# A change to a kernel

A Trainium2 kernel in Tile for eight cores. Each change is traced through the code before it is run; then its result is given, and at the end why.

## The inputs

From the reference program:

~~~python
kernel_name = 'mk_adaln_d2_jaxref_r4_b434e5'
~~~

The reference program's inputs, by name, type and shape, before any split over the cores:

~~~text
L0_attn_hidden_states: bfloat16 [4, 1024, 256]
L0_attn_Wq: bfloat16 [256, 256]
L0_attn_Wk_down: bfloat16 [64, 256]
L0_attn_Wv_down: bfloat16 [64, 256]
L0_attn_q_to_latent: bfloat16 [16, 16, 64]
L0_attn_v_up: bfloat16 [16, 64, 16]
L0_attn_Wout: bfloat16 [256, 256]
L0_ffn_Wr: bfloat16 [256, 16]
L0_ffn_br: bfloat16 [16]
L0_ffn_W1: bfloat16 [16, 256, 256]
L0_ffn_b1: bfloat16 [16, 256]
L0_ffn_g1: bfloat16 [16, 256]
L0_ffn_be1: bfloat16 [16, 256]
L0_ffn_W2: bfloat16 [16, 256, 256]
L0_ffn_b2: bfloat16 [16, 256]
L0_c: bfloat16 [4, 256]
L0_wmod: bfloat16 [256, 1536]
L1_attn_w_qkv: bfloat16 [768, 256]
L1_attn_w_proj: bfloat16 [256, 256]
L1_attn_b_proj: bfloat16 [256]
L1_attn_w_dwc: bfloat16 [256, 3]
L1_attn_b_dwc: bfloat16 [256]
L1_ffn_router_w: bfloat16 [256, 8]
L1_ffn_router_b: bfloat16 [8]
L1_ffn_expert_w: bfloat16 [8, 256, 256]
L1_ffn_expert_b: bfloat16 [8, 256]
L1_c: bfloat16 [4, 256]
L1_wmod: bfloat16 [256, 1536]
~~~

## The kernel

This version passes the check below. Parts that the changes do not touch are left out, as marked.

~~~python
import contextlib
import numpy as np
import ml_dtypes
import concourse.bass as bass
from concourse import mybir
from concourse.kernels.custom_comms.mesh import tile_mesh_allgather_device
BF = mybir.dt.bfloat16
F32 = mybir.dt.float32
I32 = mybir.dt.int32
ACTF = mybir.ActivationFunctionType
ALU = mybir.AluOpType
AX = mybir.AxisListType
# ... lines 13 to 37 left out
        for hq in range(4):
# ... lines 39 to 41 left out
def kernel(tc, ins, outs):
    nc = tc.nc
    out = outs[0]
    V, A, G, PE, SY = nc.vector, nc.scalar, nc.gpsimd, nc.tensor, nc.sync
# ... lines 46 to 52 left out
    with contextlib.ExitStack() as es:
        W = es.enter_context(tc.tile_pool(name="w", bufs=1))
        S = es.enter_context(tc.tile_pool(name="s", bufs=3))
        PS = es.enter_context(tc.tile_pool(name="ps", bufs=2, space=bass.MemoryType.PSUM))
        def pbig():
            return PS.tile([128, 2, 512], F32, name="pbig", tag="big", bufs=2)
        def pmid(name="pmid"):
            return PS.tile([128, 512], F32, name=name, tag="mid", bufs=2)
        def pacc(name="pacc"):
            return PS.tile([128, 512], F32, name=name, tag="acc", bufs=2)
        def bfv(ps):
            return ps.bitcast(BF)
# ... lines 65 to 74 left out
        A.dma_start(out=com[:, 0:456], in_=com_d[:, 0:456])
        load_wmod(A, 0, 0, 512)
        ident = com[:, 0:128]
        upper = com[:, 128:256]
        hmask = com[:, 256:264]
        iota1 = com[:, 264:328]
        ones = com[:, 328:456]
        denp = com[:, 456:584].rearrange("p (q x) -> p q x", q=4)
        bcsel = com[:, 584:1096].rearrange("p (q x) -> p q x", q=4)
        hid = ins["L0_attn_hidden_states"][0].rearrange("(j t c p) e -> c t p j e", t=2, c=2, p=64)
        xo = W.tile([128, 4, 256], BF, name="xo")
# ... lines 86 to 92 left out
        A.dma_start(out=wk_nat[0:64, :], in_=ins["L0_attn_Wk_down"][:, :])
        A.dma_start(out=wk_nat[64:128, :], in_=ins["L0_attn_Wk_down"][:, :])
        wq_nat = W.tile([128, 2, 256], BF, name="wq_nat")
        A.dma_start(out=wq_nat[:], in_=ins["L0_attn_Wq"][:, :].rearrange("(c p) e -> p c e", p=128))
        q2l = W.tile([128, 2, 64], BF, name="q2l")
        A.dma_start(out=q2l[:], in_=ins["L0_attn_q_to_latent"][:, :, :].rearrange("(c h) d l -> (h d) c l", c=2))
# ... lines 99 to 104 left out
        wout_nat = W.tile([128, 2, 256], BF, name="wout_nat")
        SY.dma_start(out=wout_nat[:], in_=ins["L0_attn_Wout"][:, :].rearrange("(c p) e -> p c e", p=128))
        wr = W.tile([128, 2, 16], BF, name="wr")
        SY.dma_start(out=wr[:], in_=ins["L0_ffn_Wr"][:, :].rearrange("(c p) e -> p c e", p=128))
        brow = W.tile([128, 16], BF, name="brow")
# ... lines 110 to 130 left out
        wp_nat = W.tile([128, 2, 256], BF, name="wp_nat")
        SY.dma_start(out=wp_nat[:], in_=ins["L1_attn_w_proj"][:, :].rearrange("(c p) e -> p c e", p=128))
        bprow = W.tile([1, 256], BF, name="bprow")
        SY.dma_start(out=bprow[:], in_=ins["L1_attn_b_proj"][:].unsqueeze(0))
# ... lines 135 to 141 left out
        SY.dma_start(out=rbrow[:], in_=ins["L1_ffn_router_b"][:].unsqueeze(0))
# ... lines 143 to 151 left out
        G.memset(mhalf[:], -0.5)
        sel16 = W.tile([128, 16, 64], BF, name="sel16")
        iotaE = W.tile([128, 64, 16], BF, name="iotaE")
        def layernorm(xs, n, tag):
            st = S.tile([128, n, 6], F32, name="st" + tag, tag="st%d" % n)
            mv = S.tile([128, n, 2], F32, name="mv" + tag, tag="mv%d" % n)
            rs = S.tile([128, n], F32, name="rs" + tag, tag="rs%d" % n)
            for i, x in enumerate(xs):
                V.bn_stats(out=st[:, i, :], in_=x)
                V.bn_aggr(out=mv[:, i, :], in_=st[:, i, :])
            V.tensor_scalar(out=rs[:], in0=mv[:, :, 1], scalar1=1e-5, scalar2=None, op0=ALU.add)
            G.tensor_tensor(out=rs[:], in0=rs[:], in1=mhalf[:, 0:n], op=ALU.pow)
            return mv, rs
        def norm_apply(dst, x, mv, rs, i):
            V.tensor_scalar(out=dst, in0=x, scalar1=mv[:, i, 0:1], scalar2=rs[:, i:i + 1], op0=ALU.subtract, op1=ALU.mult)
        mods = W.tile([128, 2, 6, 2], F32, name="mods")
        sc = W.tile([128, 2, 2], BF, name="sc")
        gmod = W.tile([128, 2, 2, 2], F32, name="gmod")
        gbc = W.tile([128, 2, 256], F32, name="gbc")
        def silu_c(ly):
            th = S.tile([128, 2], F32, name="th")
            A.activation(out=th[:], in_=cT[:, ly, :], func=ACTF.Tanh, scale=0.5)
            V.tensor_scalar(out=th[:], in0=th[:], scalar1=1.0, scalar2=0.5, op0=ALU.add, op1=ALU.mult)
            V.tensor_tensor(out=sc[:, ly, :], in0=th[:], in1=cT[:, ly, :], op=ALU.mult)
        def mod_cols(ly, ks):
            pm = pmid("modp")
            for k in ks:
                for cc in range(2):
                    col = 2 * k + cc
                    for kc in range(2):
                        PE.matmul(pm[:, col:col + 1], lhsT=wmod[:, ly, kc, col * 128:(col + 1) * 128],
                                  rhs=sc[:, ly, kc:kc + 1], start=(kc == 0), stop=(kc == 1))
            k0 = ks[0]
            V.tensor_copy(out=mods[:, ly, k0:k0 + len(ks), :].rearrange("p a b -> p (a b)"), in_=pm[:, 2 * k0:2 * (k0 + len(ks))])
# ... lines 186 to 192 stand in the diff
            V.tensor_scalar(out=sg[:], in0=src, scalar1=0.0, scalar2=2.0, op0=ALU.is_ge, op1=ALU.mult)
# ... lines 194 to 212 stand in the diff
        AT = AT_cm.__enter__()
        hT = AT.tile([128, 2, 8, 2, 64], BF, name="hT")
        def ln0(j):
            mv, rs = layernorm([xo[:, j, :], xt[:, j, :]], 2, "a")
            pt_ = pmid("tp")
            tv = bfv(pt_)[:, 0:512].rearrange("p (c o x) -> p c o x", c=2, o=2)
            for o, src in enumerate((xo, xt)):
                xn = S.tile([128, 256], BF, name="xn0", bufs=4)
                norm_apply(xn[:], src[:, j, :], mv, rs, o)
                for cc in range(2):
                    PE.transpose(tv[:, cc, o, :], xn[:, cc * 128:(cc + 1) * 128], ident)
            for cc in range(2):
                A.activation(out=hT[:, cc, 2 * j:2 * j + 2, :, :].rearrange("p a o x -> p o a x"),
                             in_=tv[:, cc].rearrange("p o (a x) -> p o a x", a=2),
                             func=ACTF.Identity, scale=mods[:, 0, 1, cc:cc + 1], bias=mods[:, 0, 0, cc:cc + 1])
        ln0(0)
        bd = AT.tile([128, 2, 8, 64], BF, name="bd", tag="bdwos")
        for hc in range(2):
            G.tensor_tensor(out=bd[:, hc], in0=q2l[:, hc:hc + 1, :].to_broadcast([128, 8, 64]),
                            in1=hmask.unsqueeze(2).to_broadcast([128, 8, 64]), op=ALU.mult)
        wkT = AT.tile([128, 2, 128], BF, name="wkT")
        pk = pmid("pk")
        for cc in range(2):
            PE.transpose(bfv(pk)[:, cc * 128:(cc + 1) * 128], wk_nat[:, cc * 128:(cc + 1) * 128], ident)
        V.tensor_scalar(out=wkT[:], in0=bfv(pk)[:, 0:256].rearrange("p (a b) -> p a b", a=2), scalar1=0.125,
                        scalar2=None, op0=ALU.mult)
        wql = AT.tile([128, 2, 1024], BF, name="wql", tag="wqlpw")
        for hc in range(2):
            pw = pbig()
            for cc in range(2):
                PE.matmul(pw[:, cc, :], lhsT=wq_nat[:, hc, cc * 128:(cc + 1) * 128], rhs=bd[:, hc].rearrange("p a b -> p (a b)"),
                          start=True, stop=True)
                if cc == 0:
                    A.copy(out=wql[:, cc, hc * 512:(hc + 1) * 512], in_=pw[:, cc, :])
                else:
                    V.tensor_copy(out=wql[:, cc, hc * 512:(hc + 1) * 512], in_=pw[:, cc, :])
        wv = AT.tile([128, 2, 256], BF, name="wv")
        pv = pmid("pv")
        for cc in range(2):
            PE.matmul(pv[:, cc * 256:(cc + 1) * 256], lhsT=wv_nat[:, cc * 128:(cc + 1) * 128],
                      rhs=vup[:].rearrange("p a b -> p (a b)"), start=True, stop=True)
        A.copy(out=wv[:].rearrange("p a b -> p (a b)"), in_=pv[:])
        for j in range(1, 4):
            ln0(j)
        kT = AT.tile([128, 8, 128], BF, name="kT")
        qT = AT.tile([128, 8, 512], BF, name="qT")
        vv = AT.tile([128, 8, 16, 32], BF, name="vv")
        G.memset(vv[:, :, :, 16:32], 0.0)
        def make_k(half):
            pk2 = pmid("pk2")
            for cc in range(2):
                PE.matmul(pk2[:], lhsT=wkT[:, cc, :], rhs=hT[:, cc, 4 * half:4 * half + 4].rearrange("p a b c -> p (a b c)"),
                          start=(cc == 0), stop=(cc == 1))
            V.tensor_copy(out=kT[:, 4 * half:4 * half + 4, :].rearrange("p a b -> p (a b)"), in_=pk2[:])
        def make_q(hp, eng):
            pq = pmid("pq")
            for cc in range(2):
                PE.matmul(pq[:].rearrange("p (a b) -> p a b", a=8), lhsT=wql[:, cc, hp * 128:(hp + 1) * 128],
                          rhs=hT[:, cc, :, 0, :], start=(cc == 0), stop=(cc == 1))
            if eng is A:
                A.copy(out=qT[:, hp, :], in_=pq[:])
            else:
                V.tensor_copy(out=qT[:, hp, :], in_=pq[:])
        def make_v(k, eng):
            pvv = pmid("pvv")
            for kk in range(2):
                for cc in range(2):
                    PE.matmul(pvv[:, kk * 256:(kk + 1) * 256], lhsT=hT[:, cc, k + kk].rearrange("p a b -> p (a b)"),
                              rhs=wv[:, cc, :], start=(cc == 0), stop=(cc == 1))
            o_ = vv[:, k:k + 2, :, 0:16]
            i_ = pvv[:].rearrange("p (k a b) -> p k a b", k=2, a=16)
            if eng is A:
# ... lines 285 to 343 stand in the diff
                    for k in blocks:
                        items.append((hp, k, 64 if k == nb - 1 else 128))
                chunks, cur, used = [], [], 0
                for it in items:
                    if used + it[2] > 512:
                        chunks.append(cur)
                        cur, used = [], 0
# ... lines 351 to 358 stand in the diff
                        for hh in range(2):
                            PE.matmul(st[:, hh, n:n + w_], lhsT=kT[64 * hh:64 * hh + 64, k, :],
                                      rhs=qT[64 * hh:64 * hh + 64, 2 * q + hp, 128 * j + 128 - w_:128 * j + 128],
                                      start=True, stop=True)
                        place[(hp, k)] = pos + n
                        n += w_
                    last_exp[0] = A.activation(out=pt_[:, :, pos:pos + n], in_=st[:, :, 0:n], func=ACTF.Exp)
                    for hp, k, w_ in ch:
                        if k == nb - 1:
                            o_ = place[(hp, nb - 2)]
                            wv_ = pt_[:, :, o_:o_ + 256].rearrange("p a (w x) -> p a w x", x=128)[:, :, :, 0:64]
# ... lines 370 to 431 stand in the diff
            PE.matmul(pcs[:, 16:32], lhsT=upper, rhs=sel[:, 1, :], start=False, stop=True)
            dd = S.tile([128, 2], F32, name="dd", bufs=2)
            V.tensor_tensor(out=dd[:], in0=m8[:, :, 0], in1=m8[:, :, 1], op=ALU.subtract)
            tau = S.tile([128, 2], F32, name="tau", bufs=2)
            A.activation(out=tau[:], in_=dd[:], func=ACTF.Tanh, scale=0.5)
            V.scalar_tensor_tensor(out=pmv[:, g], in0=pcs[:, 0:32].rearrange("p (t e) -> p t e", t=2), scalar=1.0, in1=sel[:],
                                   op0=ALU.add, op1=ALU.mult)
            Pm = F.tile([128, 2, 64, 16], BF, name="Pm", bufs=1)
# ... lines 440 to 445 stand in the diff
                    pg = pmid("pg")
                    for t in range(2):
                        PE.matmul(pg[:], lhsT=xn2[:, t, cc * 128:(cc + 1) * 128],
                                  rhs=Pm[:, t, :, 8 * half:8 * half + 8].rearrange("p s e -> p e s"), start=(t == 0), stop=(t == 1))
                    src = pg[:].rearrange("p (a b) -> p a b", a=8)
                    if g == 0 or cc == 0:
                        V.tensor_scalar(out=xg[:, cc, 8 * half:8 * half + 8, :], in0=src, scalar1=mods[:, 0, 4, cc:cc + 1],
                                        scalar2=mods[:, 0, 3, cc:cc + 1], op0=ALU.mult, op1=ALU.add)
# ... lines 454 to 459 stand in the diff
                ph = pmid("ph")
                for q in range(2):
                    for ei in range(2):
                        e = 4 * p2 + 2 * q + ei
                        o_ = ph[64 * ei:64 * ei + 64, q * 256:(q + 1) * 256]
                        PE.matmul(o_, lhsT=sel16[:, e, :], rhs=b12[:, 0, :], start=True, stop=False, tile_position=(0, 64 * ei))
                        for cc in range(2):
                            PE.matmul(o_, lhsT=xg[:, cc, e, :], rhs=w1[:, cc, e, :], start=False, stop=(cc == 1),
                                      tile_position=(0, 64 * ei))
                mv, rs = layernorm([ph[:, 0:256], ph[:, 256:512]], 2, "c")
                for q in range(2):
# ... lines 471 to 476 stand in the diff
                V.tensor_scalar(out=w2g[:], in0=tau[:], scalar1=-0.5, scalar2=0.5, op0=ALU.mult, op1=ALU.add)
                eq1 = S.tile([128, 2, 16], F32, name="eq1", bufs=2)
                V.tensor_tensor(out=eq1[:], in0=lg[:], in1=m8[:, :, 0:1].to_broadcast([128, 2, 16]), op=ALU.is_ge)
                V.tensor_tensor(out=eq1[:], in0=eq1[:], in1=tau[:].unsqueeze(2).to_broadcast([128, 2, 16]), op=ALU.mult)
                wgt = S.tile([128, 2, 16], BF, name="wgt", bufs=2)
                wgf = S.tile([128, 2, 16], F32, name="wgf", bufs=2)
                V.tensor_tensor(out=wgf[:], in0=sel[:], in1=w2g[:].unsqueeze(2).to_broadcast([128, 2, 16]), op=ALU.mult)
                V.tensor_tensor(out=wgt[:], in0=wgf[:], in1=eq1[:], op=ALU.add)
            for t in range(2):
                V.tensor_tensor(out=Pw[:, t], in0=Pm[:, t], in1=wgt[:, t:t + 1, :].to_broadcast([128, 64, 16]), op=ALU.mult)
            PT = F.tile([128, 8, 2, 128], BF, name="PT", bufs=2)
            for hf in range(2):
                ptp = pmid("ptp")
                for pr in range(4):
                    for t in range(2):
                        o_ = (pr * 2 + t) * 128
# ... lines 493 to 500 stand in the diff
                pzz = pbig()
                pz = pzz[:, 0, :]
                pzv = pz.rearrange("p (q c x) -> p q c x", q=2, c=2)
                for q in range(2):
                    p_ = 2 * p2 + q
                    for cc in range(2):
                        PE.matmul(pzv[:, q, cc, :], lhsT=b12[:, 2, cc * 128:(cc + 1) * 128],
                                  rhs=sel16[:, 2 * p_:2 * p_ + 2, :].rearrange("p a b -> p (a b)"), start=True, stop=False)
                        PE.matmul(pzv[:, q, cc, :], lhsT=z[:, p_, cc * 128:(cc + 1) * 128], rhs=dr[:, p_, :], start=False, stop=True)
                a = S.tile([128, 2, 2, 2, 64], BF, name="a")
                gl = A.activation(out=a[:].rearrange("p q c e x -> p (q c e x)"), in_=pz, func=ACTF.Gelu)
                after(gl, first_dep)
                for q in range(2):
                    for ei in range(2):
                        e = 4 * p2 + 2 * q + ei
                        o_ = pzz[64 * ei:64 * ei + 64, 1, q * 256:(q + 1) * 256]
                        PE.matmul(o_, lhsT=sel16[:, e, :], rhs=b12[:, 1, :], start=True, stop=False, tile_position=(0, 64 * ei))
                        for cc in range(2):
                            PE.matmul(o_, lhsT=a[:, q, cc, ei, :], rhs=w2[:, cc, e, :], start=False, stop=(cc == 1),
                                      tile_position=(0, 64 * ei))
                ye = S.tile([128, 2, 256], BF, name="ye")
                yef = ye[:].rearrange("p a b -> p (a b)")
                if p2 % 2 == 0 and g == 0:
                    V.tensor_copy(out=yef, in_=pzz[:, 1, :])
                else:
                    A.copy(out=yef, in_=pzz[:, 1, :])
                for q in range(2):
                    for t in range(2):
                        PE.matmul(ya[:, t * 256:(t + 1) * 256], lhsT=PT[:, 2 * p2 + q, t, :], rhs=ye[:, q, :],
                                  start=(p2 == 0 and q == 0 and t == 0), stop=(p2 == 3 and q == 1), skip_group_check=True)
            tmp = S.tile([128, 2, 256], F32, name="ytmp", bufs=2)
# ... lines 532 to 565 stand in the diff
            pbp = pmid("pbp")
            for oc in range(2):
                PE.matmul(pbp[:, oc:oc + 1], lhsT=bprow[:, oc * 128:(oc + 1) * 128], rhs=ones[0:1, 0:1], start=True, stop=True)
# ... lines 569 to 575 stand in the diff
                    PE.matmul(pbb[:, oc * 128:(oc + 1) * 128], lhsT=bdb[:, cc, :], rhs=wpT[:, cc, oc * 128:(oc + 1) * 128],
# ... lines 577 to 590 stand in the diff
        hh1 = F2.tile([128, 2, 512], BF, name="hh1")
        for g in range(2):
            mv, rs = layernorm([x2[:, 2 * g, :], x2[:, 2 * g + 1, :]], 2, "d")
            ptx = pmid("ptx")
            tv = bfv(ptx)[:, 0:512].rearrange("p (c x) -> p c x", c=2)
            for t in range(2):
                xn = S2.tile([128, 256], BF, name="xn3")
                norm_apply(xn[:], x2[:, 2 * g + t, :], mv, rs, t)
                for cc in range(2):
                    PE.transpose(tv[:, cc, 128 * t:128 * t + 128], xn[:, cc * 128:(cc + 1) * 128], ident)
            for cc in range(2):
                A.activation(out=hh1[:, cc, 256 * g:256 * g + 256], in_=tv[:, cc, :], func=ACTF.Identity,
                             scale=mods[:, 1, 1, cc:cc + 1], bias=mods[:, 1, 0, cc:cc + 1])
        halo = F2.tile([128, 2, 2, 8], BF, name="halo")
        V.tensor_copy(out=halo[:], in_=hh1[:].rearrange("p c (w x) -> p c x w", x=64)[:, :, 0:64:63, :])
        halos = F2.tile([128, 8, 32], BF, name="halos")
        tile_mesh_allgather_device(tc, halos[:], halo[:].rearrange("p a b c -> p (a b c)"), "R p f -> S p R f", replica_groups=GROUPS)
        kvp = pacc("kvp")
        for j in range(4):
            pkv = pmid("pkv")
# ... lines 611 to 613 left out
            V.tensor_scalar(out=r[:], in0=pkv[:, 0:256], scalar1=0.0, scalar2=1e-6, op0=ALU.max, op1=ALU.add)
            r2 = S2.tile([128, 256], F32, name="rk2", tag="f256b")
            A.activation(out=r2[:], in_=r[:], func=ACTF.Square)
            k3 = S2.tile([128, 256], F32, name="k3", tag="f256c")
            V.tensor_tensor(out=k3[:], in0=r[:], in1=r2[:], op=ALU.mult)
            ks = S.tile([128, 16], F32, name="ks")
            V.tensor_reduce(out=ks[:], in_=k3[:].rearrange("p (a b) -> p a b", a=16), axis=AX.X, op=ALU.add)
            kr = S.tile([128, 16], F32, name="kr")
            V.reciprocal(out=kr[:], in_=ks[:])
            kn = S2.tile([128, 16, 16], BF, name="kn")
            V.tensor_tensor(out=kn[:], in0=k3[:].rearrange("p (a b) -> p a b", a=16),
                            in1=kr[:].unsqueeze(2).to_broadcast([128, 16, 16]), op=ALU.mult)
            v1 = F2.tile([128, 16, 17], BF, name="v1", bufs=4)
            G.memset(v1[:, :, 16:17], 1.0)
            A.copy(out=v1[:, :, 0:16], in_=pkv[:, 256:512].rearrange("p (a b) -> p a b", a=16))
            for hc in range(2):
                PE.matmul(kvp[:, hc * 136:hc * 136 + 136], lhsT=kn[:, hc * 8:hc * 8 + 8, :].rearrange("p a b -> p (a b)"),
                          rhs=v1[:, hc * 8:hc * 8 + 8, :].rearrange("p a b -> p (a b)"),
                          start=(hc == 0 and j == 0), stop=(j == 3), skip_group_check=True)
        kvm = F2.tile([128, 2, 8, 17], F32, name="kvm")
        V.tensor_tensor(out=kvm[:], in0=kvp[:, 0:272].rearrange("p (h a b) -> p h a b", h=2, a=8),
                        in1=hmask.unsqueeze(1).unsqueeze(3).to_broadcast([128, 2, 8, 17]), op=ALU.mult)
        kvc = F2.tile([128, 2, 17], F32, name="kvc")
        V.tensor_reduce(out=kvc[:], in_=kvm[:].rearrange("p h a b -> p h b a"), axis=AX.X, op=ALU.add)
        kvs = F2.tile([128, 8, 34], F32, name="kvs")
        tile_mesh_allgather_device(tc, kvs[:], kvc[:].rearrange("p a b -> p (a b)"), "R p f -> S p R f", replica_groups=GROUPS)
        r3 = F2.tile([128, 2, 528], BF, name="r3")
        for oc in range(2):
            pq = pmid("pq1")
            for cc in range(2):
                PE.matmul(pq[:], lhsT=wqT[:, cc, oc * 128:(oc + 1) * 128], rhs=hh1[:, cc, :], start=(cc == 0), stop=(cc == 1))
            r = S2.tile([128, 512], F32, name="r", tag="f512a", bufs=2)
            V.tensor_scalar(out=r[:], in0=pq[:], scalar1=0.0, scalar2=1e-6, op0=ALU.max, op1=ALU.add)
            r2 = S2.tile([128, 512], F32, name="r2", tag="f512b", bufs=2)
            A.activation(out=r2[:], in_=r[:], func=ACTF.Square)
            V.tensor_tensor(out=r3[:, oc, 0:512], in0=r[:], in1=r2[:], op=ALU.mult)
        hx = F2.tile([128, 2, 16], BF, name="hx")
        V.tensor_copy(out=hx[:].rearrange("p a b -> p (a b)"), in_=halos[:, bass.ds(vpeer, 1), :].rearrange("p a b -> p (a b)"))
        pqx = pmid("pqx")
        for oc in range(2):
# ... lines 654 to 657 left out
        V.tensor_scalar(out=rx[:], in0=pqx[:, 0:32].rearrange("p (a b) -> p a b", a=2), scalar1=0.0, scalar2=1e-6,
                        op0=ALU.max, op1=ALU.add)
        rx2 = S.tile([128, 2, 16], F32, name="rx2")
        V.tensor_tensor(out=rx2[:], in0=rx[:], in1=rx[:], op=ALU.mult)
        V.tensor_tensor(out=r3[:, :, 512:528], in0=rx[:], in1=rx2[:], op=ALU.mult)
        kvt = F2.tile([128, 2, 17], F32, name="kvt")
        V.tensor_tensor(out=kvt[:].rearrange("p a b -> p (a b)"), in0=kvc[:].rearrange("p a b -> p (a b)"),
                        in1=kvs[:, bass.ds(vpeer, 1), :].rearrange("p a b -> p (a b)"), op=ALU.add)
        kvb = F2.tile([128, 2, 8, 17], BF, name="kvb")
        V.tensor_scalar(out=kvt[:, :, 16], in0=kvt[:, :, 16], scalar1=1e-6, scalar2=None, op0=ALU.add)
        V.tensor_tensor(out=kvb[:], in0=kvt[:].unsqueeze(2).to_broadcast([128, 2, 8, 17]),
                        in1=hmask.unsqueeze(1).unsqueeze(3).to_broadcast([128, 2, 8, 17]), op=ALU.mult)
# ... lines 670 to 688 left out
        V.tensor_copy(out=ox[:, :, 0, 0:8], in_=tx[:, :, 0:8])
        V.tensor_copy(out=ox[:, :, 1, 1:9], in_=tx[:, :, 8:16])
        V.tensor_copy(out=oo[:, :, :, 65], in_=ox[:, :, 0, bass.ds(vpar, 8)])
        V.tensor_copy(out=oo[:, :, :, 0], in_=ox[:, :, 1, bass.ds(vpar, 8)])
# ... lines 693 to 699 left out
        for j in range(4):
            py = pmid("py1")
            n_ = 0
# ... lines 703 to 714 left out
        for hf in range(2):
            mv, rs = layernorm([x3[:, 2 * hf, :], x3[:, 2 * hf + 1, :]], 2, "e")
            ptx = pmid("ptx")
# ... lines 718 to 727 left out
            plg = pmid("plg1")
# ... lines 729 to 752 left out
        V.tensor_copy(out=sel8[:], in_=ident[0:8, 0:8].unsqueeze(2).to_broadcast([8, 8, 128]))
        cc_ = es.enter_context(tc.collective(replica_groups=GROUPS, shared_outs=[e_[:] for e_ in every], sems=4))
        for hf in range(2):
# ... lines 756 to 760 left out
            for e2 in range(4):
# ... lines 762 to 770 left out
                for ei in range(2):
                    for t in range(2):
                        for cc in range(2):
                            PE.matmul(yb[:, t * 256:(t + 1) * 256], lhsT=hs[:, ei, cc, t * 128:(t + 1) * 128],
                                      rhs=we[:, cc, 2 * e2 + ei, :], start=False, stop=(e2 == 3 and ei == 1 and cc == 1),
                                      skip_group_check=True)
            tmp = S2.tile([128, 2, 256], F32, name="ytmp", bufs=2)
            for t in range(2):
# ... lines 779 to 781 left out
                inc = cc_.remote_dma_broadcast_einops(every[j][:], ob[:, j, :], remote_sem=cc_.sems[j], repeat="R p f -> S p R f")
# ... lines 783 to 786 left out
~~~

## The check

Each version is built for the chip and then run in the instruction-level simulator with its race detector on. The run must end, and the outputs must be finite and agree with the reference within bounds. A version can fail by a data race, a semaphore race, a deadlock, NaN or inf, wrong values, a read of memory that it has not written, or a refusal by the build. The simulator fills memory that was never written with NaN and refuses most reads of bytes that still belong to an earlier tile. Tile gives a tile its slot at its first write; tiles of one tag take their slots in the order in which the code first writes them, while other ready work may be reordered; a deadlock over slots is found when the kernel is built.

## Change 1, to the kernel above

~~~diff
--- before.py
+++ after.py
@@ -186,7 +186,7 @@
             for k in ks:
                 if k in (1, 4):
                     V.tensor_scalar(out=mods[:, ly, k, :], in0=mods[:, ly, k, :], scalar1=1.0, scalar2=None, op0=ALU.add)
-        def gates(ly):
+        def gate_vec(ly):
             src = mods[:, ly, 2:6:3, :]
             sg = S.tile([128, 2, 2], F32, name="sg")
             ab = S.tile([128, 2, 2], F32, name="ab")
@@ -194,19 +194,22 @@
             V.scalar_tensor_tensor(out=ab[:], in0=sg[:], scalar=-1.0, in1=src, op0=ALU.add, op1=ALU.mult)
             V.tensor_scalar(out=ab[:], in0=ab[:], scalar1=0.25, scalar2=None, op0=ALU.max)
             V.scalar_tensor_tensor(out=gmod[:, ly], in0=sg[:], scalar=-1.0, in1=ab[:], op0=ALU.add, op1=ALU.mult)
+        def gate_rows(ly):
             hi = S.tile([128, 2], BF, name="ghi")
             lo = S.tile([128, 2], F32, name="glo")
             V.tensor_copy(out=hi[:], in_=gmod[:, ly, 1, :])
             V.tensor_tensor(out=lo[:], in0=gmod[:, ly, 1, :], in1=hi[:], op=ALU.subtract)
             dg = S.tile([128, 2, 2, 128], BF, name="dg", bufs=1)
             for cc in range(2):
-                V.tensor_scalar(out=dg[:, 0, cc, :], in0=ident, scalar1=gmod[:, ly, 1, cc:cc + 1], scalar2=None, op0=ALU.mult)
-                V.tensor_scalar(out=dg[:, 1, cc, :], in0=ident, scalar1=lo[:, cc:cc + 1], scalar2=None, op0=ALU.mult)
+                G.tensor_scalar(out=dg[:, 0, cc, :], in0=ident, scalar1=gmod[:, ly, 1, cc:cc + 1], scalar2=None, op0=ALU.mult)
+                G.tensor_scalar(out=dg[:, 1, cc, :], in0=ident, scalar1=lo[:, cc:cc + 1], scalar2=None, op0=ALU.mult)
+            yield 4
             pg = pmid("pgate")
             for cc in range(2):
                 for q in range(2):
                     PE.matmul(pg[:, cc * 128:(cc + 1) * 128], lhsT=ones, rhs=dg[:, q, cc, :], start=(q == 0), stop=(q == 1))
             V.tensor_copy(out=gbc[:, ly, :], in_=pg[:, 0:256])
+            yield 1
         silu_c(0)
         mod_cols(0, (0, 1))
         AT_cm = tc.tile_pool(name="at", bufs=1)
@@ -285,59 +288,130 @@
                 A.copy(out=o_, in_=i_)
             else:
                 V.tensor_copy(out=o_, in_=i_)
-        make_k(0)
-        make_q(0, V)
-        make_q(1, A)
-        make_v(0, V)
-        make_q(2, V)
-        make_q(3, A)
-        make_q(4, V)
-        make_q(5, A)
-        make_q(6, V)
-        make_q(7, A)
-        make_v(2, V)
-        make_k(1)
-        make_v(4, V)
-        make_v(6, V)
-        V.tensor_copy(out=iotaE[:], in_=iota1.unsqueeze(2).to_broadcast([128, 64, 16]))
-        mod_cols(0, (2, 3, 4, 5))
-        gates(0)
         woT = AT.tile([128, 4, 256], BF, name="woT")
-        wos = AT.tile([128, 2, 512], BF, name="wos", tag="bdwos")
-        G.memset(wos[:], 0.0)
-        for ec in range(2):
-            V.tensor_scalar(out=wos[:, ec, :].rearrange("p (a b) -> p a b", b=32)[:, :, 0:16],
-                            in0=wout_nat[:, ec, :].rearrange("p (a b) -> p a b", b=16),
-                            scalar1=gmod[:, 0, 0, ec:ec + 1], scalar2=None, op0=ALU.mult)
-        po = pmid("po")
-        for q in range(4):
+        wrs = W.tile([128, 2, 16], BF, name="wrs")
+        rbias = W.tile([128, 16], F32, name="rbias")
+        def small_weights():
+            mod_cols(0, (2, 3, 4, 5))
+            gate_vec(0)
+            wos = AT.tile([128, 2, 512], BF, name="wos", tag="bdwos")
+            G.memset(wos[:], 0.0)
             for ec in range(2):
-                PE.transpose(bfv(po)[:, q * 256 + ec * 128:q * 256 + (ec + 1) * 128], wos[:, ec, q * 128:(q + 1) * 128], ident)
-        V.tensor_copy(out=woT[:].rearrange("p a b -> p (a b)"), in_=bfv(po)[:, 0:1024])
-        wrs = W.tile([128, 2, 16], BF, name="wrs")
-        for cc in range(2):
-            V.tensor_scalar(out=wrs[:, cc, :], in0=wr[:, cc, :], scalar1=mods[:, 0, 4, cc:cc + 1], scalar2=None, op0=ALU.mult)
-        sbb = W.tile([128, 2, 128], BF, name="sbb")
-        for cc in range(2):
-            V.tensor_scalar(out=sbb[:, cc, :], in0=ones, scalar1=mods[:, 0, 3, cc:cc + 1], scalar2=None, op0=ALU.mult)
-        pbr0 = pmid("pbr0")
-        for cc in range(2):
-            PE.matmul(pbr0[:, 0:16], lhsT=sbb[:, cc, :], rhs=wr[:, cc, :], start=(cc == 0), stop=False)
-        PE.matmul(pbr0[:, 0:16], lhsT=ones, rhs=brow[:], start=False, stop=True)
-        rbias = W.tile([128, 16], F32, name="rbias")
-        V.tensor_copy(out=rbias[:], in_=pbr0[:, 0:16])
-        G.memset(sel16[:], 0.0)
-        V.tensor_copy(out=sel16[0:16], in_=ident[0:16, 0:16].unsqueeze(2).to_broadcast([16, 16, 64]))
+                G.tensor_scalar(out=wos[:, ec, :].rearrange("p (a b) -> p a b", b=32)[:, :, 0:16],
+                                in0=wout_nat[:, ec, :].rearrange("p (a b) -> p a b", b=16),
+                                scalar1=gmod[:, 0, 0, ec:ec + 1], scalar2=None, op0=ALU.mult)
+            G.memset(sel16[:], 0.0)
+            V.tensor_copy(out=sel16[0:16], in_=ident[0:16, 0:16].unsqueeze(2).to_broadcast([16, 16, 64]))
+            for cc in range(2):
+                V.tensor_scalar(out=wrs[:, cc, :], in0=wr[:, cc, :], scalar1=mods[:, 0, 4, cc:cc + 1], scalar2=None, op0=ALU.mult)
+            sbb = W.tile([128, 2, 128], BF, name="sbb")
+            for cc in range(2):
+                G.tensor_scalar(out=sbb[:, cc, :], in0=ones, scalar1=mods[:, 0, 3, cc:cc + 1], scalar2=None, op0=ALU.mult)
+            yield 4
+            po = pmid("po")
+            for q in range(4):
+                for ec in range(2):
+                    PE.transpose(bfv(po)[:, q * 256 + ec * 128:q * 256 + (ec + 1) * 128], wos[:, ec, q * 128:(q + 1) * 128], ident)
+            V.tensor_copy(out=woT[:].rearrange("p a b -> p (a b)"), in_=bfv(po)[:, 0:1024])
+            yield 1
+            pbr0 = pmid("pbr0")
+            for cc in range(2):
+                PE.matmul(pbr0[:, 0:16], lhsT=sbb[:, cc, :], rhs=wr[:, cc, :], start=(cc == 0), stop=False)
+            PE.matmul(pbr0[:, 0:16], lhsT=ones, rhs=brow[:], start=False, stop=True)
+            V.tensor_copy(out=rbias[:], in_=pbr0[:, 0:16])
+            yield 2
+            yield from gate_rows(0)
         x1 = W.tile([128, 4, 256], F32, name="x1")
-        last_exp = [None]
-        def attention(j):
+        xn2s, lgs = {}, {}
+        tasks = []
+        clock = [0, 0]
+        def spawn(gen, delay=0, prio=1):
+            clock[1] += 1
+            tasks.append([clock[0] + delay, prio, clock[1], gen])
+        def run_due(budget):
+            n = 0
+            while True:
+                due = [t for t in tasks if t[0] <= clock[0]]
+                if not due:
+                    return
+                t = min(due, key=lambda t: (t[1], t[2]))
+                if t[1] > 0 and n >= budget:
+                    return
+                n += 1
+                try:
+                    t[0] = clock[0] + next(t[3])
+                except StopIteration:
+                    tasks.remove(t)
+        av_done, tail_step = set(), {-1: -9}
+        def unit_av(j, q, pt_, place, av, dn):
             nb = 2 * j + 2
-            ncol = nb * 128 - 64
+            while tail_step.get(j - 1, clock[0]) + 2 > clock[0]:
+                yield 1
+            av_done.add(4 * j + q)
+            order = [nb - 1] + list(range(nb - 1))
+            for n_, k in enumerate(order):
+                w_ = 64 if k == nb - 1 else 128
+                for part in range(2):
+                    for hp in range(2):
+                        for hh in range(2):
+                            hq = 2 * hp + hh
+                            o_ = place[(hp, k)]
+                            rows = slice(32 * hq, 32 * hq + 32)
+                            PE.matmul(av[rows, q, 128 - w_:128] if part == 0 else dn[rows, 128 - w_:128],
+                                      lhsT=vv[:, k, 4 * q + hq, :] if part == 0 else denp[:, q, :],
+                                      rhs=pt_[:, hh, o_:o_ + w_], start=(n_ == 0 and q == 0),
+                                      stop=(n_ == nb - 1 and (part == 0 or q == 3)),
+                                      skip_group_check=True, tile_position=(0, 32 * hq))
+            if q == 3:
+                spawn(tile_tail(j, av, dn), 0, 0)
+            yield 1
+        def tile_tail(j, av, dn):
+            rec = S.tile([128, 128], BF, name="rec", bufs=2)
+            with nc.allow_low_precision("bf16 reciprocal feeds a bf16 product"):
+                V.reciprocal(out=rec[:], in_=dn[:, 0:128])
+            yield 2
+            tail_step[j] = clock[0]
+            prb = pmid("prb").rearrange("p (q x) -> p q x", q=4)
+            for q in range(4):
+                PE.matmul(prb[:, q, :], lhsT=bcsel[:, q, :], rhs=rec[:], start=True, stop=True)
             hdT = S.tile([128, 4, 128], BF, name="hdT", bufs=2)
-            av = pacc("av").rearrange("p (q x) -> p q x", q=4)
-            dn = pacc("dnm")
+            osb = S.tile([128, 4, 128], F32, name="osb", bufs=1)
+            if j == 3:
+                A.copy(out=osb[:], in_=av)
+                V.tensor_tensor(out=hdT[:], in0=osb[:], in1=prb, op=ALU.mult)
+            else:
+                V.tensor_copy(out=osb[:], in_=prb)
+                V.tensor_tensor(out=hdT[:], in0=av, in1=osb[:], op=ALU.mult)
+            yield 2
+            py = pmid("py")
             for q in range(4):
-                pt_ = AT.tile([128, 2, 2 * 960 + 64], BF, name="pt", bufs=3)
+                PE.matmul(py[:, 0:256], lhsT=hdT[:, q, :], rhs=woT[:, q, :], start=(q == 0), stop=(q == 3))
+            V.tensor_tensor(out=x1[:, j, :], in0=py[:, 0:256], in1=xo[:, j, :], op=ALU.add)
+            g, t = j // 2, j % 2
+            if t == 0:
+                xn2s[g] = AT.tile([128, 2, 256], BF, name="xn2", bufs=2)
+                lgs[g] = S.tile([128, 2, 16], F32, name="lg", bufs=2)
+            xn2, lg = xn2s[g], lgs[g]
+            mv, rs = layernorm([x1[:, j, :]], 1, "b")
+            norm_apply(xn2[:, t, :], x1[:, j, :], mv, rs, 0)
+            yield 3
+            ptx = pmid("ptx")
+            for cc in range(2):
+                PE.transpose(bfv(ptx)[:, cc * 128:(cc + 1) * 128], xn2[:, t, cc * 128:(cc + 1) * 128], ident)
+            h2T = S.tile([128, 2, 128], BF, name="h2T")
+            V.tensor_copy(out=h2T[:].rearrange("p a b -> p (a b)"), in_=bfv(ptx)[:, 0:256])
+            yield 1
+            plg = pmid("plg")
+            for cc in range(2):
+                PE.matmul(plg[:, 0:16], lhsT=h2T[:, cc, :], rhs=wrs[:, cc, :], start=(cc == 0), stop=(cc == 1))
+            V.tensor_tensor(out=lg[:, t, :], in0=plg[:, 0:16], in1=rbias[:], op=ALU.add)
+            if j == 1:
+                spawn(ffn_a(0), 0)
+            yield 1
+        units = []
+        for j in range(4):
+            nb = 2 * j + 2
+            for q in range(4):
                 items = []
                 for hp in range(2):
                     blocks = list(range(nb)) if hp == 0 else [nb - 2, nb - 1] + list(range(nb - 2))
@@ -351,8 +425,23 @@
                     cur.append(it)
                     used += it[2]
                 chunks.append(cur)
+                units.append((j, q, chunks))
+        last_exp = [None]
+        def attention():
+            acc = {}
+            for j, q, chunks in units:
+                nb = 2 * j + 2
+                if q == 0:
+                    acc[j] = (pacc("av").rearrange("p (q x) -> p q x", q=4), pacc("dnm"))
                 pos, place = 0, {}
-                for ch in chunks:
+                for ci, ch in enumerate(chunks):
+                    if ci == 0:
+                        while 4 * j + q >= 3 and 4 * j + q - 3 not in av_done:
+                            clock[0] += 1
+                            run_due(2)
+                    yield (j, q, ci)
+                    if ci == 0:
+                        pt_ = AT.tile([128, 2, 2 * 960 + 64], BF, name="pt", bufs=3)
                     st = pbig()
                     n = 0
                     for hp, k, w_ in ch:
@@ -370,62 +459,19 @@
                             V.tensor_tensor(out=wv_, in0=wv_, in1=mask[:].unsqueeze(1).unsqueeze(1).to_broadcast([128, 2, 2, 64]),
                                             op=ALU.mult)
                     pos += n
-                order = [nb - 1] + list(range(nb - 1))
-                for n_, k in enumerate(order):
-                    w_ = 64 if k == nb - 1 else 128
-                    for part in range(2):
-                        for hp in range(2):
-                            for hh in range(2):
-                                hq = 2 * hp + hh
-                                o_ = place[(hp, k)]
-                                rows = slice(32 * hq, 32 * hq + 32)
-                                PE.matmul(av[rows, q, 128 - w_:128] if part == 0 else dn[rows, 128 - w_:128],
-                                          lhsT=vv[:, k, 4 * q + hq, :] if part == 0 else denp[:, q, :],
-                                          rhs=pt_[:, hh, o_:o_ + w_], start=(n_ == 0 and q == 0),
-                                          stop=(n_ == nb - 1 and (part == 0 or q == 3)),
-                                          skip_group_check=True, tile_position=(0, 32 * hq))
-            rec = S.tile([128, 128], BF, name="rec", bufs=2)
-            with nc.allow_low_precision("bf16 reciprocal feeds a bf16 product"):
-                V.reciprocal(out=rec[:], in_=dn[:, 0:128])
-            prb = pmid("prb").rearrange("p (q x) -> p q x", q=4)
-            for q in range(4):
-                PE.matmul(prb[:, q, :], lhsT=bcsel[:, q, :], rhs=rec[:], start=True, stop=True)
-            osb = S.tile([128, 4, 128], F32, name="osb", bufs=1)
-            if j == 3:
-                A.copy(out=osb[:], in_=av)
-                V.tensor_tensor(out=hdT[:], in0=osb[:], in1=prb, op=ALU.mult)
-            else:
-                V.tensor_copy(out=osb[:], in_=prb)
-                V.tensor_tensor(out=hdT[:], in0=av, in1=osb[:], op=ALU.mult)
-            py = pmid("py")
-            for q in range(4):
-                PE.matmul(py[:, 0:256], lhsT=hdT[:, q, :], rhs=woT[:, q, :], start=(q == 0), stop=(q == 3))
-            V.tensor_tensor(out=x1[:, j, :], in0=py[:, 0:256], in1=xo[:, j, :], op=ALU.add)
+                spawn(unit_av(j, q, pt_, place, *acc[j]), 2, 0)
         F = AT
         x2 = W.tile([128, 4, 256], F32, name="x2")
         pmv = W.tile([128, 2, 2, 16], BF, name="pmv")
+        fouts = {}
         def ffn_a(g):
-            xn2 = F.tile([128, 2, 256], BF, name="xn2", bufs=2)
-            plg = pmid("plg")
-            for t in range(2):
-                j = 2 * g + t
-                mv, rs = layernorm([x1[:, j, :]], 1, "b")
-                norm_apply(xn2[:, t, :], x1[:, j, :], mv, rs, 0)
-                ptx = pmid("ptx")
-                for cc in range(2):
-                    PE.transpose(bfv(ptx)[:, cc * 128:(cc + 1) * 128], xn2[:, t, cc * 128:(cc + 1) * 128], ident)
-                h2T = S.tile([128, 2, 128], BF, name="h2T")
-                V.tensor_copy(out=h2T[:].rearrange("p a b -> p (a b)"), in_=bfv(ptx)[:, 0:256])
-                for cc in range(2):
-                    PE.matmul(plg[:, 16 * t:16 * t + 16], lhsT=h2T[:, cc, :], rhs=wrs[:, cc, :], start=(cc == 0), stop=(cc == 1))
-            lg = S.tile([128, 2, 16], F32, name="lg", bufs=2)
-            V.tensor_tensor(out=lg[:], in0=plg[:, 0:32].rearrange("p (t e) -> p t e", t=2),
-                            in1=rbias[:].unsqueeze(1).to_broadcast([128, 2, 16]), op=ALU.add)
+            xn2, lg = xn2s[g], lgs[g]
             m8 = S.tile([128, 2, 8], F32, name="m8", bufs=2)
             for t in range(2):
                 V.max(out=m8[:, t, :], in_=lg[:, t, :])
             sel = S.tile([128, 2, 16], BF, name="sel", bufs=2)
             V.tensor_tensor(out=sel[:], in0=lg[:], in1=m8[:, :, 1:2].to_broadcast([128, 2, 16]), op=ALU.is_ge)
+            yield 2
             pcs = pmid("pcs")
             PE.matmul(pcs[:, 0:16], lhsT=upper, rhs=sel[:, 0, :], start=True, stop=True)
             PE.matmul(pcs[:, 16:32], lhsT=ones, rhs=sel[:, 0, :], start=True, stop=False)
@@ -440,6 +486,7 @@
             Pw = F.tile([128, 2, 64, 16], BF, name="Pw", tag="wqlpw", bufs=1)
             for t in range(2):
                 V.tensor_tensor(out=Pm[:, t], in0=iotaE[:], in1=pmv[:, g, t:t + 1, :].to_broadcast([128, 64, 16]), op=ALU.is_equal)
+            yield 3
             xg = F.tile([128, 2, 16, 64], BF, name="xg", bufs=1)
             for half in range(2):
                 for cc in range(2):
@@ -454,6 +501,7 @@
                     else:
                         A.activation(out=xg[:, cc, 8 * half:8 * half + 8, :], in_=src, func=ACTF.Identity,
                                      scale=mods[:, 0, 4, cc:cc + 1], bias=mods[:, 0, 3, cc:cc + 1])
+                    yield 1
             z = F.tile([128, 8, 256], BF, name="z", bufs=2)
             dr = F.tile([128, 8, 128], BF, name="dr", bufs=2)
             for p2 in range(4):
@@ -471,6 +519,7 @@
                     V.scalar_tensor_tensor(out=z[:, 2 * p2 + q, :], in0=ph[:, q * 256:(q + 1) * 256], scalar=mv[:, q, 0:1],
                                            in1=G1[:, 2 * p2 + q, :], op0=ALU.subtract, op1=ALU.mult)
                     G.tensor_tensor(out=dr[:, 2 * p2 + q, :], in0=ident, in1=rs[:, q:q + 1].to_broadcast([128, 128]), op=ALU.mult)
+                yield 2
             if True:
                 a_ = 0.5
                 w2g = S.tile([128, 2], F32, name="w2g", bufs=2)
@@ -493,8 +542,12 @@
                         for ei in range(2):
                             PE.transpose(bfv(ptp)[64 * ei:64 * ei + 64, o_:o_ + 128], Pw[:, t, :, 8 * hf + 2 * pr + ei], ident,
                                          tile_position=(0, 64 * ei))
-                V.tensor_copy(out=PT[:, 4 * hf:4 * hf + 4].rearrange("p a b c -> p (a b c)"), in_=bfv(ptp)[:, 0:1024])
-            return z, PT, dr
+                if g == 0 and hf == 0:
+                    A.copy(out=PT[:, 4 * hf:4 * hf + 4].rearrange("p a b c -> p (a b c)"), in_=bfv(ptp)[:, 0:1024])
+                else:
+                    V.tensor_copy(out=PT[:, 4 * hf:4 * hf + 4].rearrange("p a b c -> p (a b c)"), in_=bfv(ptp)[:, 0:1024])
+                yield 1
+            fouts[g] = (z, PT, dr)
         def ffn_b(g, z, PT, dr, first_dep):
             ya = pacc("ya")
             for p2 in range(4):
@@ -532,34 +585,40 @@
             V.tensor_tensor(out=tmp[:], in0=ya[:].rearrange("p (a b) -> p a b", a=2),
                             in1=gbc[:, 0:1, :].to_broadcast([128, 2, 256]), op=ALU.mult)
             V.tensor_tensor(out=x2[:, 2 * g:2 * g + 2, :], in0=tmp[:], in1=x1[:, 2 * g:2 * g + 2, :], op=ALU.add)
-        attention(0)
-        attention(1)
         wqT = W.tile([128, 2, 768], BF, name="wqT")
         wps = W.tile([128, 3, 2, 256], BF, name="wps")
         bias_bc = W.tile([128, 256], F32, name="bias_bc")
         def l1_weights():
             silu_c(1)
-            mod_cols(1, (0, 1, 2, 3, 4, 5))
-            gates(1)
+            yield 1
+            mod_cols(1, (0, 1, 2))
+            yield 1
+            mod_cols(1, (3, 4, 5))
+            gate_vec(1)
+            yield 2
+            yield from gate_rows(1)
             for cc in range(2):
                 pq_ = pmid("pwq")
                 for oc in range(6):
                     PE.transpose(bfv(pq_)[:, oc * 128:(oc + 1) * 128], wqkv_nat[:, oc, cc * 128:(cc + 1) * 128], ident)
                 V.tensor_copy(out=wqT[:, cc, :], in_=bfv(pq_)[:, 0:768])
+                yield 1
             wsc = W.tile([128, 2, 3], F32, name="wsc")
             V.tensor_copy(out=wsc[:], in_=wdw[:])
             V.tensor_scalar(out=wsc[:, :, 1], in0=wsc[:, :, 1], scalar1=1.0, scalar2=None, op0=ALU.add)
             wpg = W.tile([128, 2, 256], BF, name="wpg")
             for oc in range(2):
-                V.tensor_scalar(out=wpg[:, oc, :], in0=wp_nat[:, oc, :], scalar1=gmod[:, 1, 0, oc:oc + 1], scalar2=None, op0=ALU.mult)
+                G.tensor_scalar(out=wpg[:, oc, :], in0=wp_nat[:, oc, :], scalar1=gmod[:, 1, 0, oc:oc + 1], scalar2=None, op0=ALU.mult)
             wpT = W.tile([128, 2, 256], BF, name="wpT")
+            yield 3
             for cc in range(2):
                 pp_ = pmid("pwp")
                 for oc in range(2):
                     PE.transpose(bfv(pp_)[:, oc * 128:(oc + 1) * 128], wpg[:, oc, cc * 128:(cc + 1) * 128], ident)
                 V.tensor_copy(out=wpT[:, cc, :], in_=bfv(pp_)[:, 0:256])
                 for s in range(3):
-                    V.tensor_scalar(out=wps[:, s, cc, :], in0=wpT[:, cc, :], scalar1=wsc[:, cc, s:s + 1], scalar2=None, op0=ALU.mult)
+                    G.tensor_scalar(out=wps[:, s, cc, :], in0=wpT[:, cc, :], scalar1=wsc[:, cc, s:s + 1], scalar2=None, op0=ALU.mult)
+                yield 1
             bdb = W.tile([128, 2, 128], BF, name="bdb")
             V.tensor_copy(out=bdb[:], in_=bdw[:].unsqueeze(2).to_broadcast([128, 2, 128]))
             bpc = W.tile([128, 2], F32, name="bpc")
@@ -569,7 +628,8 @@
             V.tensor_tensor(out=bpc[:], in0=pbp[:, 0:2], in1=gmod[:, 1, 0, :], op=ALU.mult)
             dgb = W.tile([128, 2, 128], BF, name="dgb")
             for oc in range(2):
-                V.tensor_scalar(out=dgb[:, oc, :], in0=ident, scalar1=bpc[:, oc:oc + 1], scalar2=None, op0=ALU.mult)
+                G.tensor_scalar(out=dgb[:, oc, :], in0=ident, scalar1=bpc[:, oc:oc + 1], scalar2=None, op0=ALU.mult)
+            yield 3
             pbb = pmid("pbb")
             for oc in range(2):
                 for cc in range(2):
@@ -577,14 +637,36 @@
                               start=(cc == 0), stop=False)
                 PE.matmul(pbb[:, oc * 128:(oc + 1) * 128], lhsT=ones, rhs=dgb[:, oc, :], start=False, stop=True)
             V.tensor_copy(out=bias_bc[:], in_=pbb[:, 0:256])
-        l1_weights()
-        fA = ffn_a(0)
-        attention(2)
-        attention(3)
+            yield 1
+        with tc.manual_schedule(engines={mybir.EngineType.PE}):
+            make_k(0)
+            make_q(0, V)
+            make_q(1, A)
+            make_v(0, V)
+            pre = {(0, 1, 0): [lambda: make_q(2, V), lambda: make_q(3, A)],
+                   (0, 2, 0): [lambda: make_q(4, V), lambda: make_q(5, A)],
+                   (0, 3, 0): [lambda: make_q(6, V), lambda: make_q(7, A)],
+                   (1, 0, 0): [lambda: make_v(2, V)],
+                   (1, 2, 0): [lambda: make_k(1)],
+                   (1, 3, 0): [lambda: make_v(4, V)],
+                   (2, 3, 0): [lambda: make_v(6, V)]}
+            spawn(small_weights(), 2, 1)
+            for key in attention():
+                for f in pre.get(key, []):
+                    f()
+                if key == (1, 1, 0):
+                    V.tensor_copy(out=iotaE[:], in_=iota1.unsqueeze(2).to_broadcast([128, 64, 16]))
+                    spawn(l1_weights(), 0, 2)
+                run_due(2)
+                clock[0] += 1
+            while tasks:
+                run_due(4)
+                clock[0] += 1
         le = last_exp[0]
-        fB = ffn_a(1)
-        ffn_b(0, *fA, le)
-        ffn_b(1, *fB, le)
+        for _ in ffn_a(1):
+            pass
+        ffn_b(0, *fouts[0], le)
+        ffn_b(1, *fouts[1], le)
         AT_cm.__exit__(None, None, None)
         F2 = es.enter_context(tc.tile_pool(name="f", bufs=1, reuse_waits="tile"))
         S2 = es.enter_context(tc.tile_pool(name="s2", bufs=3, reuse_waits="tile"))
~~~

### Trace

1. Diff, in order.
 - `gates` splits into `gate_vec` and the generator `gate_rows`. The `dg` scalings move from V to G, with `yield`s around `pgate` (tag "mid").
 - The straight-line `make_*` calls leave. `small_weights` becomes a generator; `woT`, `wrs`, `rbias` are hoisted; `wos` and `sbb` scalings go to G.
 - New `tasks`, `clock`, `spawn`, `run_due`, `unit_av`, `tile_tail`; tags "acc", "mid", `rec`, `osb`, `hdT`, `xn2`, `lg`.
 - `attention` becomes a generator over `units`; `pt` keeps `bufs=3`.
 - `ffn_a` and `l1_weights` become generators. Layer-1 `mod_cols` splits in two. One PT copy moves to A. `wpg`, `wps`, `dgb` scalings go to G.
 - The driver runs under `tc.manual_schedule(engines={PE})`, with `pre` callbacks.

2. Are the new G operands legal? `ident` and `ones` are slices of `com`; `gmod`, `lo`, `mods`, `wout_nat`, `wp_nat`, `wpT`, `wsc`, `bpc` are SBUF tiles; the outputs `dg`, `wos`, `sbb`, `wpg`, `wps`, `dgb` are SBUF too. The Trainium skill says GpSimd cannot touch PSUM, and none of these do. The pointer scalars are F32 [128,1]. The new `A.copy` reads `bfv(ptp)` in PSUM at bf16, a read of the kind ScalarE already makes in `ln0`.

3. First trips of the clock. For j=0, nb=2 and the items total 384 columns, one chunk. At clock 0, (0,0,0): nothing is due; then unit 0 is emitted, reading `qT` 0 and 1, made before the loop, and av0 is due at 3. At clock 1, `make_q` 2, 3, then unit 1. At clock 2, `make_q` 4, 5, and `small_weights` runs its first part (mods 2..5, gates, `wos`, `sel16`, `wrs`, `sbb`), due again at 6. Unit 2 follows.
 For unit 3 the test `4 * j + q - 3 not in av_done` holds, so clock becomes 4 and av0, av1 are emitted. Then (0,3,0) makes `qT` 6, 7. Each score read follows its `make_q`.

4. Is `woT` written before `tile_tail(0)` reads it? (1,0,0) is clock 5. For j=1 the items are 448 per hp, two chunks, and (1,0,1) is clock 6, where `small_weights` emits `po` and `woT`. At clock 7 av3 runs and spawns tail 0, whose reciprocal is emitted; n is then 2, so the budget holds `small_weights` until clock 8, where `rbias` is written. Tail 0 sets `tail_step[0]` at 9 and reads `woT` at 12. `wrs` (2) and `rbias` (8) precede `plg`, which comes after 15. The order holds with room.

5. Are `kT` and `vv` in time? j=1 scores use blocks 0..3, from `make_k(0)`; its AV uses `vv` 2, 3 from (1,0,0), while av4 runs at 12. j=2 scores need block 4, after `make_k(1)` at (1,2,0), clock 9; `make_v(4)` is at (1,3,0). j=3 needs `vv` 6, 7, made at (2,3,0), before unit 12 exists.

6. Can "acc" deadlock the PE order? `pacc` is called early, but the slot comes at the first write, in `unit_av(j, 0)`. That waits on `tail_step.get(j - 1, clock[0]) + 2 > clock[0]`. For j=1, tail 0 emits its reads of `dn` at 7 and of `av` at 9; av4 waits at 9 and 10 and is emitted at 12. The releases therefore depend only on PE work ahead of av4. The same guard covers j=2 and j=3.

7. Could q=1 be emitted before q=0, breaking `start=(n_ == 0 and q == 0)`? The condition depends only on the clock and `tail_step`, so it opens for both at the same clock, and `min(due, key=(prio, seq))` takes the older. q=0 goes first. Its starting matmuls clear each 32-row quadrant of the `av` and `dn` banks once; later columns overwrite where the bit is clear, as the Trainium skill describes.

8. Slots of `pt`, three in all: unit u is first written after `u - 3` is in `av_done`, which is set in the same step that emits that AV, without a yield between. So the exp that waits for the slot has its releasing matmuls ahead on PE. Scores take "big" with two slots, and a tile lives within one chunk, so no loop forms there.

9. "mid" has two slots and PE is in program order. Does any tile stay open across a `yield`? `pgate`, `po`, `pbr0`, `prb`, `py`, `ptx`, `plg`, `pcs`, `pg`, `ph`, `ptp`, `pwq`, `pwp`, `pbp`, `pbb` are each written and read between two yields. `modp` is copied out inside `mod_cols`. No task holds a "mid" bank while another is emitted.

10. `dg` has `bufs=1` and does live across `yield 4`. Could layer 1 write it between? `gate_rows(0)` starts at 10 and emits `pgate` at 14, in (2,0,0): av6 is n=1 and this task n=2. `l1_weights` first runs at 12 with `silu_c(1)`, and at 13 three prio-0 tasks use the budget; at 14 the budget is again spent. Its `gate_rows(1)` is still two steps off, so the first `dg` is freed by PE work emitted earlier.

11. Other tiles held over yields: `rec` (2), `hdT` (2), `h2T` (3), with tails far apart; `osb` (1) opens and closes in one step. `xn2` and `lg` have two slots for two values of g. `wos` (tag "bdwos") follows the last read of `bd`. `Pw` (tag "wqlpw") follows `make_q(7)`, clock 4. `Pm`, `Pw`, `xg` (1) are reused only by `ffn_a(1)`, after the loop has drained `ffn_a(0)`. `iotaE` is written at clock 7, ahead of any `Pm`.

12. Split `mod_cols(1, ...)`: (0,1,2) copies columns 0:6, (3,4,5) copies 6:12, and `gate_vec(1)` reads k=2 and 5 afterwards. `lg` per t adds `rbias` to `plg[:, 0:16]`, the same sum. All Python loops end: each yield is at least 1, tasks are removed on `StopIteration`, and prio-0 work ignores the budget, so the AV wait cannot starve. Space is unchanged apart from lifetimes.

13. Weighing: no step met a fault. The riskiest new access is the next tile's AV write into the two "acc" banks under a fixed PE order; the `tail_step` guard closes it. The other thin place, `dg` across a yield, closes by the clock count of step 10. What remains is `manual_schedule`, whose workings are not printed. The forecast is that the version passes.

Verdict before the run: it passes the check (chance of passing: 82 in 100).

### Result

The version passed the check.

## Why change 1 passed

A near version deadlocked:

~~~text
concourse.bass_interp.DeadlockException: Deadlock detected!
Tile dnm_483 (needed by I-604, InstMatmult from kernel.py::356) is waiting for a slot of tag 'acc' of pool 'ps' (bufs=2); all of that tag's slots are held by av_352, av_482.
If the tiles on a line above must be live at the same time, raise bufs= for their tag or give some of them another tag.
Core 0, ins I-605, InstMatmult from kernel.py::356 deadlocked waiting for instruction I-604, InstMatmult from kernel.py::356 to start in instruction I-605
Core 0, ins I-606, InstMatmult from kernel.py::356 deadlocked waiting for instruction I-605, InstMatmult from kernel.py::356 to start in instruction I-606
[cut]
~~~

From that version to this one:

~~~diff
--- before.py
+++ after.py
@@ -343,6 +343,10 @@
                 except StopIteration:
                     tasks.remove(t)
+        av_done, tail_step = set(), {-1: -9}
         def unit_av(j, q, pt_, place, av, dn):
             nb = 2 * j + 2
+            while tail_step.get(j - 1, clock[0]) + 2 > clock[0]:
+                yield 1
+            av_done.add(4 * j + q)
             order = [nb - 1] + list(range(nb - 1))
             for n_, k in enumerate(order):
@@ -360,5 +364,5 @@
                                       skip_group_check=True, tile_position=(0, 32 * hq))
             if q == 3:
-                spawn(tile_tail(j, av, dn), 2)
+                spawn(tile_tail(j, av, dn), 0, 0)
             yield 1
         def tile_tail(j, av, dn):
@@ -366,4 +370,6 @@
             with nc.allow_low_precision("bf16 reciprocal feeds a bf16 product"):
                 V.reciprocal(out=rec[:], in_=dn[:, 0:128])
+            yield 2
+            tail_step[j] = clock[0]
             prb = pmid("prb").rearrange("p (q x) -> p q x", q=4)
             for q in range(4):
@@ -428,8 +434,13 @@
                 if q == 0:
                     acc[j] = (pacc("av").rearrange("p (q x) -> p q x", q=4), pacc("dnm"))
-                pt_ = AT.tile([128, 2, 2 * 960 + 64], BF, name="pt", bufs=3)
                 pos, place = 0, {}
                 for ci, ch in enumerate(chunks):
+                    if ci == 0:
+                        while 4 * j + q >= 3 and 4 * j + q - 3 not in av_done:
+                            clock[0] += 1
+                            run_due(2)
                     yield (j, q, ci)
+                    if ci == 0:
+                        pt_ = AT.tile([128, 2, 2 * 960 + 64], BF, name="pt", bufs=3)
                     st = pbig()
                     n = 0
~~~

In the passing version the "acc" tag has two slots and each attention tile needs two: `av` and `dnm`. PE runs in written order under `tc.manual_schedule`. The next tile's first `dnm` matmuls must therefore be written after the `prb` matmuls of the previous `tile_tail`, because the multiply that last reads the old `av` needs `prb`. The line that ensures this is `while tail_step.get(j - 1, clock[0]) + 2 > clock[0]:`. With `tail_step[0]` set at clock 9, in the step that writes `prb` and the `hdT` multiply, unit (1, 0) is written at clock 12.

The near version lacks that guard and has `spawn(tile_tail(j, av, dn), 2)`, at default priority 1. Counted from the printed lines, its tail 0 and its unit (1, 0) both fall due at clock 8, and the unit, at priority 0, goes first. The message fits: `av_482` had taken the slot freed by the reciprocal's read of the old `dn`, while `av_352` stayed live. `dnm_483` waited for `av_352`, whose release needed `prb` matmuls behind I-604 in the PE order. That these are tiles 0 and 1 is likely; the message names no `j`.

The rule, that the release of the slot which an instruction of a fixed-order engine needs must not depend on work later than that instruction on that engine, follows from the code and the message. This deadlock does not reach a chip if found at build.

The trace in hindsight. Step 6 decided it: `av4` waits at 9 and 10 and is emitted at 12, after tail 0's last read of `av` is written at 9. Recounted from `spawn`, `run_due` and the extra clock steps for units 3 and 7, those values hold, as do the clocks 6, 8 and 14 of steps 4 and 10. Step 13 left the workings of `manual_schedule` open; the near version's deadlock shows that PE order was held there, and the pass settles this version in the simulator only.

To carry over. When a PE order is fixed by hand and work is split into delayed tasks, check for each PSUM tag that every matmul needed to free a slot is written before the first matmul that needs that slot. Include task priorities and due times in that count.
